# A change to a kernel

A Trainium2 kernel in Tile for eight cores. Each change is traced through the code before it is run; then its result is given, and at the end why.

## The inputs

From the reference program:

~~~python
kernel_name = 'mk_xattn_ffn_d1_seqx_r8_8a40aa'
~~~

The reference program's inputs, by name, type and shape, before any split over the cores:

~~~text
x: bfloat16 [4, 256, 128]
ctx_768: bfloat16 [4, 256, 96]
L0_xattn_q_w: bfloat16 [128, 128]
L0_xattn_q_b: bfloat16 [128]
L0_xattn_kv_w: bfloat16 [96, 256]
L0_xattn_kv_b: bfloat16 [256]
L0_xattn_proj_w: bfloat16 [128, 128]
L0_xattn_proj_b: bfloat16 [128]
L0_ffn_ln1_w: bfloat16 [128]
L0_ffn_ln2_w: bfloat16 [128]
L0_ffn_Wq: bfloat16 [128, 128]
L0_ffn_bq: bfloat16 [128]
L0_ffn_Wk: bfloat16 [128, 32]
L0_ffn_bk: bfloat16 [32]
L0_ffn_Wv: bfloat16 [128, 32]
L0_ffn_bv: bfloat16 [32]
L0_ffn_qn_w: bfloat16 [8]
L0_ffn_kn_w: bfloat16 [8]
L0_ffn_Wg: bfloat16 [8, 8]
L0_ffn_bg: bfloat16 [8]
L0_ffn_Wo: bfloat16 [128, 128]
L0_ffn_bo: bfloat16 [128]
L0_ffn_Wr: bfloat16 [128, 8]
L0_ffn_br: bfloat16 [8]
L0_ffn_W1: bfloat16 [8, 128, 512]
L0_ffn_b1: bfloat16 [8, 512]
L0_ffn_W2: bfloat16 [8, 256, 128]
L0_ffn_b2: bfloat16 [8, 128]
~~~

## The kernel

This version passes the check below. Lines that stand in the diff are not repeated here, as marked.

~~~python
# ... lines 1 to 4 stand in the diff
F32 = mybir.dt.float32
BF = mybir.dt.bfloat16
HF = mybir.dt.float16
U32 = mybir.dt.uint32
AF = mybir.ActivationFunctionType
OP = mybir.AluOpType
AX = mybir.AxisListType
NEG = -1.0e30
SC = 8.0 ** -0.5
def input_shard_spec():
    ab = ("core_a", "core_b")
    return {"x": (ab, "hbm", None), "ctx_768": (ab, None, None)}
def _core_table():
    inv = 1.0 / 10000.0 ** (np.arange(0, 8, 2, dtype=np.float32) / 8)
    t = np.arange(256, dtype=np.float32)
    f = t[:, None] * inv[None, :].astype(np.float32)
    c, s = np.cos(f), np.sin(f)
    tab = np.zeros((8, 128, 20), np.float32)
    for r in range(8):
        h = r % 2
        cc, ss = c[h * 128:(h + 1) * 128], s[h * 128:(h + 1) * 128]
        tab[r, :, 0:4] = cc
# ... lines 27 to 406 stand in the diff
~~~

## The check

Each version is built for the chip and then run in the instruction-level simulator with its race detector on. The run must end, and the outputs must be finite and agree with the reference within bounds. A version can fail by a data race, a semaphore race, a deadlock, NaN or inf, wrong values, a read of memory that it has not written, or a refusal by the build. The simulator fills memory that was never written with NaN and refuses most reads of bytes that still belong to an earlier tile. Tile gives a tile its slot at its first write; tiles of one tag take their slots in the order in which the code first writes them, while other ready work may be reordered; a deadlock over slots is found when the kernel is built.

## Change 1, to the kernel above

~~~diff
--- before.py
+++ after.py
@@ -1,4 +1,3 @@
-import math
 import numpy as np
 import concourse.bass as bass
 from concourse import mybir
@@ -27,380 +26,435 @@
         tab[r, :, 4:8] = cc
         tab[r, :, 8:12] = -ss
         tab[r, :, 12:16] = ss
-        tab[r, :, 16] = 0.0 if h else NEG
+        tab[r, :, 16] = float(h)
     return tab.reshape(8 * 128, 20)
-def _const_pack():
+def _small_pack():
     p = np.arange(128)
-    ident = np.eye(128, dtype=np.float32)
+    jm = ((p[:, None] // 8) % 4 == np.arange(4)[None, :]).astype(np.float32)
+    iota = np.tile(np.arange(8, dtype=np.float32), (128, 1))
+    return np.concatenate([jm, iota], axis=1)
+def _big_pack():
+    p = np.arange(128)
     causal = np.where(p[:, None] <= p[None, :], 0.0, NEG).astype(np.float32)
     block = (p[:, None] // 8 == p[None, :] // 8).astype(np.float32)
     e8 = np.zeros((128, 128), np.float32)
     e8[:8] = (np.arange(8)[:, None] == p[None, :] % 8)
-    jm = np.zeros((128, 128), np.float32)
-    jm[:4] = ((p[None, :] // 8) % 4 == np.arange(4)[:, None])
-    iota = np.tile(np.arange(8, dtype=np.float32), (128, 1))
-    delta = np.zeros((128, 512), np.float32)
-    for j in range(4):
-        delta[j, j * 128:(j + 1) * 128] = 1.0
-    return np.concatenate([ident, causal, block, e8, jm, delta, iota], axis=1)
+    return np.concatenate([causal, block, e8], axis=1)
 def kernel(tc, ins, outs):
     nc = tc.nc
+    with tc.sbuf_pool(name="sb", bufs=1) as sb, tc.psum_pool(name="ps", bufs=1) as ps:
+        with tc.manual_schedule():
+            _build(tc, nc, sb, ps, ins, outs)
+def _build(tc, nc, sb, ps, ins, outs):
     out = outs[0]
     W = lambda k: ins["L0_xattn_" + k]
     G = lambda k: ins["L0_ffn_" + k]
     row = lambda ap: ap[:].unsqueeze(0)
-    pack_np = _const_pack()
-    pack_d = nc.inline_tensor(pack_np, name="cpack")
+    col = lambda ap: ap[:].unsqueeze(1)
+    mm, tr = nc.tensor.matmul, nc.tensor.transpose
+    dve, act, pool = nc.vector, nc.scalar, nc.gpsimd
+    small_d = nc.inline_tensor(_small_pack(), name="csmall")
+    big_d = nc.inline_tensor(_big_pack(), name="cbig")
     core_d = nc.inline_tensor(_core_table(), name="ctab")
-    with tc.sbuf_pool(name="sb", bufs=1) as sb, tc.psum_pool(name="ps", bufs=1) as ps:
-        def T(shape, dt, name):
-            return sb.tile(shape, dt, name=name)
-        def PS(shape, dt, name, tag="mm", bufs=3):
-            return ps.tile(shape, dt, name=name, tag=tag, bufs=bufs)
-        pid = nc.sync.partition_id()
-        x_sb = T([128, 128], BF, "x_sb")
-        nc.sync.dma_start(out=x_sb[:], in_=ins["x"][:, :, :].rearrange("b n c -> (b n) c"))
-        ctx_sb = T([128, 2, 96], BF, "ctx_sb")
-        nc.sync.dma_start(out=ctx_sb[:], in_=ins["ctx_768"][:, :, :].rearrange("b (k p) c -> p (b k) c", p=128))
-        cp = T([128, pack_np.shape[1]], F32, "cp")
-        nc.sync.dma_start(out=cp[:], in_=pack_d[:, :])
-        wq = T([128, 128], BF, "wq")
-        nc.sync.dma_start(out=wq[:], in_=W("q_w")[:, :])
-        wkv = T([97, 256], BF, "wkv")
-        nc.sync.dma_start(out=wkv[0:96, :], in_=W("kv_w")[:, :])
-        nc.sync.dma_start(out=wkv[96:97, :], in_=row(W("kv_b")))
-        qb4 = T([4, 128], BF, "qb4")
-        nc.sync.dma_start(out=qb4[:], in_=row(W("q_b")).to_broadcast([4, 128]))
-        wp = T([128, 128], BF, "wp")
-        nc.sync.dma_start(out=wp[:], in_=W("proj_w")[:, :])
-        rows = T([1, 512], BF, "rows")
-        nc.sync.dma_start(out=rows[:, 0:128], in_=row(W("proj_b")))
-        nc.sync.dma_start(out=rows[:, 128:256], in_=row(G("ln1_w")))
-        nc.sync.dma_start(out=rows[:, 256:384], in_=row(G("bo")))
-        core = T([128, 20], F32, "core")
-        nc.sync.dma_start(out=core[:], in_=core_d[bass.ds(pid * 128, 128), :])
-        wqkv = T([128, 352], BF, "wqkv")
-        nc.sync.dma_start(out=wqkv[:, 0:128], in_=G("Wq")[:, :])
-        nc.sync.dma_start(out=wqkv[:, 128:160], in_=G("Wk")[:, :])
-        nc.sync.dma_start(out=wqkv[:, 160:192], in_=G("Wv")[:, :])
-        bqkv = T([1, 352], BF, "bqkv")
-        nc.sync.dma_start(out=bqkv[:, 0:128], in_=row(G("bq")))
-        nc.sync.dma_start(out=bqkv[:, 128:160], in_=row(G("bk")))
-        nc.sync.dma_start(out=bqkv[:, 160:192], in_=row(G("bv")))
-        qkn = T([128, 2, 8], BF, "qkn")
-        nc.sync.dma_start(out=qkn[:, 0, :], in_=row(G("qn_w")).to_broadcast([128, 8]))
-        nc.sync.dma_start(out=qkn[:, 1, :], in_=row(G("kn_w")).to_broadcast([128, 8]))
-        wg = T([8, 9], BF, "wg")
-        nc.sync.dma_start(out=wg[:, 0:8], in_=G("Wg")[:, :])
-        nc.sync.dma_start(out=wg[:, 8:9], in_=G("bg")[:].unsqueeze(1))
-        wo = T([128, 128], BF, "wo")
-        nc.sync.dma_start(out=wo[:], in_=G("Wo")[:, :])
-        ln2r = T([128, 128], BF, "ln2r")
-        nc.sync.dma_start(out=ln2r[:], in_=row(G("ln2_w")).to_broadcast([128, 128]))
-        ln2c = T([128, 1], BF, "ln2c")
-        nc.sync.dma_start(out=ln2c[:], in_=G("ln2_w")[:].unsqueeze(1))
-        wr = T([128, 8], BF, "wr")
-        nc.sync.dma_start(out=wr[:], in_=G("Wr")[:, :])
-        brB = T([128, 8], BF, "brB")
-        nc.sync.dma_start(out=brB[:], in_=row(G("br")).to_broadcast([128, 8]))
-        b1 = T([8, 512], BF, "b1")
-        nc.sync.dma_start(out=b1[:], in_=G("b1")[:, :])
-        b2 = T([8, 128], BF, "b2")
-        nc.sync.dma_start(out=b2[:], in_=G("b2")[:, :])
-        w1 = T([128, 8, 512], BF, "w1")
-        nc.sync.dma_start(out=w1[:], in_=G("W1")[:, :, :].rearrange("e d f -> d e f"))
-        w2 = T([128, 2, 8, 128], BF, "w2")
-        for k in range(2):
-            nc.sync.dma_start(out=w2[:, k, :, :], in_=G("W2")[:, k * 128:(k + 1) * 128, :].rearrange("e f d -> f e d"))
-        idf = cp[:, 0:128]
-        blk = cp[:, 256:384]
-        iota8 = cp[:, 1024:1032]
-        idb = T([128, 128], BF, "idb")
-        nc.vector.tensor_copy(idb[:], idf)
-        idh = T([128, 128], HF, "idh")
-        nc.gpsimd.tensor_copy(idh[:], idf)
-        half = T([128, 20], F32, "half")
-        nc.gpsimd.memset(half[:], -0.5)
-        wqm = T([128, 4, 4, 4, 8], BF, "wqm")
-        nc.gpsimd.memset(wqm[:], 0.0)
-        wq_v = wq[:].rearrange("c (g j d) -> c g j d", g=4, j=4)
+    def T(shape, dt, name):
+        return sb.tile(shape, dt, name=name)
+    def PS(shape, dt, name, tag):
+        return ps.tile(shape, dt, name=name, tag=tag, bufs=1)
+    def PSS(name):
+        return ps.tile([128, 2, 512], F32, name=name, tag="S", bufs=2)
+    sp = nc.sync.dma_start
+    x_sb = T([128, 128], BF, "x_sb")
+    sp(out=x_sb[:], in_=ins["x"][:, :, :].rearrange("b n c -> (b n) c"))
+    ctx_sb = T([128, 2, 96], BF, "ctx_sb")
+    act.dma_start(out=ctx_sb[:], in_=ins["ctx_768"][:, :, :].rearrange("b (k p) c -> p (b k) c", p=128))
+    wkv = T([97, 256], BF, "wkv")
+    sp(out=wkv[0:96, :], in_=W("kv_w")[:, :])
+    act.dma_start(out=wkv[96:97, :], in_=row(W("kv_b")))
+    wq = T([128, 128], BF, "wq")
+    sp(out=wq[:], in_=W("q_w")[:, :])
+    act.preload_act_table_set("natural_log_exp_and_others")
+    cs = T([128, 12], F32, "cs")
+    sp(out=cs[:], in_=small_d[:, :])
+    rows = T([1, 384], BF, "rows")
+    sp(out=rows[:, 256:384], in_=row(W("q_b")))
+    wp = T([128, 128], BF, "wp")
+    sp(out=wp[:], in_=W("proj_w")[:, :])
+    sp(out=rows[:, 0:128], in_=row(W("proj_b")))
+    wqkv = T([128, 192], BF, "wqkv")
+    sp(out=wqkv[:, 0:128], in_=G("Wq")[:, :])
+    sp(out=wqkv[:, 128:160], in_=G("Wk")[:, :])
+    sp(out=wqkv[:, 160:192], in_=G("Wv")[:, :])
+    ln1c = T([128, 1], BF, "ln1c")
+    sp(out=ln1c[:], in_=col(G("ln1_w")))
+    bB = T([128, 192], BF, "bB")
+    sp(out=bB[:, 0:128], in_=row(G("bq")).to_broadcast([128, 128]))
+    sp(out=bB[:, 128:160], in_=row(G("bk")).to_broadcast([128, 32]))
+    sp(out=bB[:, 160:192], in_=row(G("bv")).to_broadcast([128, 32]))
+    qkn = T([128, 2, 8], BF, "qkn")
+    sp(out=qkn[:, 0, :], in_=row(G("qn_w")).to_broadcast([128, 8]))
+    sp(out=qkn[:, 1, :], in_=row(G("kn_w")).to_broadcast([128, 8]))
+    pid = nc.sync.partition_id()
+    core = T([128, 20], F32, "core")
+    sp(out=core[:], in_=core_d[bass.ds(pid * 128, 128), :])
+    cb = T([128, 384], F32, "cb")
+    sp(out=cb[:], in_=big_d[:, :])
+    wg = T([8, 9], BF, "wg")
+    sp(out=wg[:, 0:8], in_=G("Wg")[:, :])
+    sp(out=wg[:, 8:9], in_=col(G("bg")))
+    wo = T([128, 128], BF, "wo")
+    sp(out=wo[:], in_=G("Wo")[:, :])
+    sp(out=rows[:, 128:256], in_=row(G("bo")))
+    ln2c = T([128, 1], BF, "ln2c")
+    sp(out=ln2c[:], in_=col(G("ln2_w")))
+    wr = T([128, 8], BF, "wr")
+    sp(out=wr[:], in_=G("Wr")[:, :])
+    brB = T([128, 8], BF, "brB")
+    sp(out=brB[:], in_=row(G("br")).to_broadcast([128, 8]))
+    w1 = T([128, 8, 512], BF, "w1")
+    sp(out=w1[:], in_=G("W1")[:, :, :].rearrange("e d f -> d e f"))
+    w2 = T([128, 2, 8, 128], BF, "w2")
+    for k in range(2):
+        sp(out=w2[:, k, :, :], in_=G("W2")[:, k * 128:(k + 1) * 128, :].rearrange("e f d -> f e d"))
+    b1 = T([8, 512], BF, "b1")
+    sp(out=b1[:], in_=G("b1")[:, :])
+    b2 = T([8, 128], BF, "b2")
+    sp(out=b2[:], in_=G("b2")[:, :])
+    idb = T([128, 128], BF, "idb")
+    idh = T([128, 128], HF, "idh")
+    idf = T([128, 128], F32, "idf")
+    ones = T([1, 128], BF, "ones")
+    oneh = T([128, 128], HF, "oneh")
+    onef = T([128, 128], BF, "onef")
+    pool.memset(onef[:], 1.0)
+    pool.affine_select(idb[:], onef[:], pattern=[[-1, 128]], compare_op=OP.is_equal, fill=0.0, base=0, channel_multiplier=1)
+    pool.memset(ones[:], 1.0)
+    ctxT = T([97, 256], BF, "ctxT")
+    pool.memset(ctxT[96:97, :], 1.0)
+    epsc = T([128, 4], F32, "epsc")
+    pool.memset(epsc[:, 0:1], 1e-5)
+    pool.memset(epsc[:, 1:2], 1e-11)
+    pool.memset(epsc[:, 2:3], 1e-6)
+    pool.tensor_copy(idh[:], idb[:])
+    pool.tensor_copy(idf[:], idb[:])
+    vA = T([128, 2, 16, 9], HF, "vA")
+    pool.memset(vA[:], 1.0)
+    vB = T([128, 2, 4, 9], HF, "vB")
+    pool.memset(vB[:], 1.0)
+    kz = T([128, 2, 4, 32], HF, "kz")
+    pool.memset(kz[:], 0.0)
+    qh = T([128, 152], HF, "qh")
+    pool.memset(qh[:, 128:152], 0.0)
+    pool.memset(oneh[:], 1.0)
+    jm = cs[:, 0:4]
+    iota8 = cs[:, 4:12]
+    def rsq(src, n, name, scale, eps):
+        a = T([128, n], F32, name + "_a")
+        act.activation(a[:], src, AF.Ln, scale=scale, bias=eps)
+        r = T([128, n], F32, name + "_r")
+        act.activation(r[:], a[:], AF.Exp, scale=-0.5)
+        return r
+    st0 = T([128, 6], F32, "st0")
+    dve.bn_stats(st0[:], x_sb[:])
+    mv0 = T([128, 2], F32, "mv0")
+    dve.bn_aggr(mv0[:], st0[:])
+    r0 = rsq(mv0[:, 1:2], 1, "r0", 1.0, epsc[:, 0:1])
+    xl = T([128, 128], HF, "xl")
+    dve.tensor_scalar(xl[:], x_sb[:], mv0[:, 0:1], r0[:], OP.subtract, OP.mult)
+    xc = T([128, 128], F32, "xc")
+    pool.tensor_scalar(xc[:], x_sb[:], mv0[:, 0:1], None, OP.subtract)
+    p_ct = PS([96, 256], BF, "p_ct", "m0")
+    for k in range(2):
+        tr(p_ct[:, k * 128:(k + 1) * 128], ctx_sb[:, k, :], idb[:])
+    act.copy(ctxT[0:96, :], p_ct[:])
+    p_xT = PS([128, 128], HF, "p_xT", "m1")
+    tr(p_xT[:], xl[:], idh[:])
+    p_k = [PS([128, 128], F32, f"p_k{k}", f"o{k}") for k in range(2)]
+    for k in range(2):
+        mm(p_k[k][:], wkv[:, 0:128], ctxT[:, k * 128:(k + 1) * 128], start=True, stop=True)
+    xlT = T([128, 128], HF, "xlT")
+    dve.tensor_copy(xlT[:], p_xT[:])
+    p_q = PS([128, 128], F32, "p_q", "m0")
+    mm(p_q[:], rows[:, 256:384], ones[:], start=True, stop=False)
+    mm(p_q[:], wq[:], xlT[:], start=False, stop=True)
+    kM = T([128, 2, 4, 128], HF, "kM")
+    for k in range(2):
         for j in range(4):
-            nc.gpsimd.tensor_copy(wqm[:, j, :, j, :], wq_v[:, :, j, :])
-        qbm = T([4, 128], BF, "qbm")
-        nc.gpsimd.tensor_tensor(qbm[:], qb4[:], cp[0:4, 512:640], OP.mult)
-        delta = T([4, 512], BF, "delta")
-        d0 = 640
-        nc.gpsimd.tensor_copy(delta[:], cp[0:4, d0:d0 + 512])
-        iota8 = cp[:, d0 + 512:d0 + 520]
-        caus = T([128, 128], BF, "caus")
-        nc.gpsimd.tensor_copy(caus[:], cp[:, 128:256])
-        e8 = T([8, 128], BF, "e8")
-        nc.gpsimd.tensor_copy(e8[:], cp[0:8, 384:512])
-        ones = T([1, 128], BF, "ones")
-        nc.gpsimd.memset(ones[:], 1.0)
-        onesc = T([128, 128], BF, "onesc")
-        nc.gpsimd.memset(onesc[:], 1.0)
-        ctxT = T([97, 256], BF, "ctxT")
-        nc.gpsimd.memset(ctxT[96:97, :], 1.0)
-        p_ct = PS([96, 256], BF, "p_ct")
-        for k in range(2):
-            nc.tensor.transpose(p_ct[:, k * 128:(k + 1) * 128], ctx_sb[:, k, :], idb[:])
-        nc.vector.tensor_copy(ctxT[0:96, :], p_ct[:])
-        p_k = PS([128, 256], F32, "p_k")
-        nc.tensor.matmul(p_k[:], wkv[:, 0:128], ctxT[:], start=True, stop=True)
-        kT = T([128, 256], HF, "kT")
-        nc.scalar.copy(kT[:], p_k[:])
-        vA = T([128, 2, 16, 9], HF, "vA")
-        nc.gpsimd.memset(vA[:], 1.0)
-        p_v = PS([128, 2, 128], F32, "p_v")
-        for k in range(2):
-            nc.tensor.matmul(p_v[:, k, :], ctxT[:, k * 128:(k + 1) * 128], wkv[:, 128:256], start=True, stop=True)
-            nc.vector.tensor_copy(vA[:, k, :, 0:8], p_v[:, k, :].rearrange("p (h d) -> p h d", d=8))
-        def ln_stats(src, name):
-            st = T([128, 6], F32, name + "_st")
-            nc.vector.bn_stats(st[:], src)
-            mv = T([128, 2], F32, name + "_mv")
-            nc.vector.bn_aggr(mv[:], st[:])
-            return mv
-        def rpow(src, name, mul, add):
-            n = src.shape[1]
-            a = T([128, n], F32, name + "_a")
-            nc.vector.tensor_scalar(a[:], src, mul, add, OP.mult, OP.add)
-            r = T([128, n], F32, name + "_r")
-            nc.gpsimd.tensor_tensor(r[:], a[:], half[:, 0:n], OP.pow)
-            return r
-        mv0 = ln_stats(x_sb[:], "ln0")
-        r0 = rpow(mv0[:, 1:2], "r0", 1.0, 1e-5)
-        xl = T([128, 128], HF, "xl")
-        nc.vector.tensor_scalar(xl[:], x_sb[:], mv0[:, 0:1], r0[:], OP.subtract, OP.mult)
-        p_xT = PS([128, 128], HF, "p_xT")
-        nc.tensor.transpose(p_xT[:], xl[:], idh[:])
-        xlT = T([128, 128], HF, "xlT")
-        nc.vector.tensor_copy(xlT[:], p_xT[:])
-        p_q = PS([128, 4, 128], F32, "p_q")
-        nc.tensor.matmul(p_q[:], qbm[:], delta[:].rearrange("k (j n) -> k j n", j=4), start=True, stop=False)
+            if j < 2:
+                act.activation(kM[:, k, j, :], p_k[k][:], AF.Copy, scale=jm[:, j:j + 1])
+        if k == 0:
+            for j in (2, 3):
+                dve.tensor_scalar(kM[:, k, j, :], p_k[k][:], jm[:, j:j + 1], None, OP.mult)
+            qT = T([128, 128], HF, "qT")
+            dve.tensor_copy(qT[:], p_q[:])
+        else:
+            for j in (2, 3):
+                dve.tensor_scalar(kM[:, k, j, :], p_k[k][:], jm[:, j:j + 1], None, OP.mult)
+    p_v = PS([128, 2, 128], F32, "p_v", "m1")
+    for k in range(2):
+        mm(p_v[:, k, :], ctxT[:, k * 128:(k + 1) * 128], wkv[:, 128:256], start=True, stop=True)
+    dve.tensor_copy(vA[:, :, :, 0:8], p_v[:].rearrange("p k (h d) -> p k h d", d=8))
+    P1 = T([128, 2, 16, 128], BF, "P1")
+    p_o = [PS([128, 8, 9], F32, f"p_o{a}", f"o{a}") for a in range(2)]
+    rl = T([128, 16], F32, "rl")
+    o1 = T([128, 16, 8], HF, "o1")
+    def s1(k, gp):
+        p_s = PSS(f"s{gp}{k}")
         for j in range(4):
-            nc.tensor.matmul(p_q[:, j, :], wqm[:, j].rearrange("c g j d -> c (g j d)"), xlT[:], start=False, stop=(j == 3))
-        qT = T([128, 4, 128], HF, "qT")
-        nc.vector.tensor_copy(qT[:, 0:2, :], p_q[:, 0:2, :])
-        nc.scalar.copy(qT[:, 2:4, :], p_q[:, 2:4, :])
-        P1 = T([128, 2, 16, 128], BF, "P1")
-        p_o = PS([128, 16, 9], F32, "p_o", tag="o", bufs=1)
-        for g in range(4):
-            for k in range(2):
-                p_s = PS([128, 4, 128], F32, f"s{g}{k}", tag="S", bufs=4)
-                nc.tensor.matmul(p_s[:], kT[32 * g:32 * g + 32, k * 128:(k + 1) * 128], qT[32 * g:32 * g + 32], start=True, stop=True)
-                nc.scalar.activation(P1[:, k, 4 * g:4 * g + 4, :], p_s[:], AF.Exp, scale=SC)
-        for h in range(16):
-            for k in range(2):
-                nc.tensor.matmul(p_o[:, h, :], P1[:, k, h, :], vA[:, k, h, :], start=(k == 0), stop=(k == 1))
-                rl = T([128, 16], F32, "rl")
-        nc.vector.reciprocal(rl[:], p_o[:, :, 8])
-        o1 = T([128, 16, 8], HF, "o1")
-        nc.vector.tensor_tensor(o1[:], p_o[:, :, 0:8], rl[:].unsqueeze(2).to_broadcast([128, 16, 8]), OP.mult)
-        p_oT = PS([128, 128], HF, "p_oT")
-        nc.tensor.transpose(p_oT[:], o1[:].rearrange("p h d -> p (h d)"), idh[:])
-        oT = T([128, 128], HF, "oT")
-        nc.vector.tensor_copy(oT[:], p_oT[:])
-        p_x1 = PS([128, 128], F32, "p_x1")
-        nc.tensor.matmul(p_x1[:], ones[:], rows[:, 0:128], start=True, stop=False)
-        nc.tensor.matmul(p_x1[:], oT[:], wp[:], start=False, stop=True)
-        x1 = T([128, 128], F32, "x1")
-        nc.vector.tensor_tensor(x1[:], p_x1[:], x_sb[:], OP.add)
-        mv1 = ln_stats(x1[:], "ln1")
-        r1 = rpow(mv1[:, 1:2], "r1", 1.0, 1e-5)
-        r2 = rpow(mv1[:, 1:2], "r2", 1.0 + 1e-6, 1e-11)
-        hh = T([128, 128], HF, "hh")
-        nc.vector.tensor_scalar(hh[:], x1[:], mv1[:, 0:1], r2[:], OP.subtract, OP.mult)
-        z = T([128, 128], F32, "z")
-        nc.vector.tensor_scalar(z[:], x1[:], mv1[:, 0:1], r1[:], OP.subtract, OP.mult)
-        p_l1 = PS([128, 1], F32, "p_l1")
-        nc.tensor.matmul(p_l1[:], rows[:, 128:256], ones[:, 0:1], start=True, stop=True)
-        ln1c = T([128, 1], F32, "ln1c")
-        nc.vector.tensor_copy(ln1c[:], p_l1[:])
-        p_hT = PS([128, 128], HF, "p_hT")
-        nc.tensor.transpose(p_hT[:], hh[:], idh[:])
-        hT = T([128, 128], HF, "hT")
-        nc.vector.tensor_scalar(hT[:], p_hT[:], ln1c[:], None, OP.mult)
-        sw_o = wqkv[:, 192:352].rearrange("c (h t d) -> c h t d", t=2, d=4)
-        sw_i = wqkv[:, 0:160].rearrange("c (h t d) -> c h t d", t=2, d=4)
-        bs_o = bqkv[:, 192:352].rearrange("c (h t d) -> c h t d", t=2, d=4)
-        bs_i = bqkv[:, 0:160].rearrange("c (h t d) -> c h t d", t=2, d=4)
-        for t in range(2):
-            nc.gpsimd.tensor_copy(sw_o[:, :, t, :], sw_i[:, :, 1 - t, :])
-            nc.gpsimd.tensor_copy(bs_o[:, :, t, :], bs_i[:, :, 1 - t, :])
-        qkf = T([128, 2, 8], F32, "qkf")
-        nc.gpsimd.tensor_copy(qkf[:], qkn[:])
-        rope = T([128, 2, 20, 8], F32, "rope")
-        for t in range(2):
-            tb = core[:, 8 * t:8 * t + 8].unsqueeze(1)
-            nc.gpsimd.tensor_tensor(rope[:, t, 0:16, :], tb.to_broadcast([128, 16, 8]), qkf[:, 0:1, :].to_broadcast([128, 16, 8]), OP.mult)
-            nc.gpsimd.tensor_tensor(rope[:, t, 16:20, :], tb.to_broadcast([128, 4, 8]), qkf[:, 1:2, :].to_broadcast([128, 4, 8]), OP.mult)
-        p_qkv = PS([128, 352], F32, "p_qkv")
-        nc.tensor.matmul(p_qkv[:], ones[:], bqkv[:], start=True, stop=False)
-        nc.tensor.matmul(p_qkv[:], hT[:], wqkv[:], start=False, stop=True)
-        sq = T([128, 160], F32, "sq")
-        nc.scalar.activation(sq[:], p_qkv[:, 0:160], AF.Square)
-        m1 = T([128, 160], F32, "m1")
-        nc.vector.tensor_tensor(m1[:], p_qkv[:, 0:160], rope[:, 0].rearrange("p h d -> p (h d)"), OP.mult)
-        m2 = T([128, 160], F32, "m2")
-        nc.vector.tensor_tensor(m2[:], p_qkv[:, 192:352], rope[:, 1].rearrange("p h d -> p (h d)"), OP.mult)
-        ssq = T([128, 20], F32, "ssq")
-        nc.vector.tensor_reduce(ssq[:], sq[:].rearrange("p (h d) -> p h d", d=8), AX.X, OP.add)
-        rn = rpow(ssq[:], "rn", 0.125, 1e-6)
-        m3 = T([128, 160], F32, "m3")
-        nc.vector.tensor_tensor(m3[:], m1[:], m2[:], OP.add)
-        qh = T([128, 16, 8], HF, "qh")
-        kh = T([128, 4, 4, 8], HF, "kh")
-        m3v = m3[:].rearrange("p (h d) -> p h d", d=8)
-        for j in range(4):
-            nc.vector.tensor_tensor(kh[:, :, j, :], m3v[:, 16:20], rn[:, 16:20].unsqueeze(2).to_broadcast([128, 4, 8]), OP.mult)
-        nc.vector.tensor_tensor(qh[:], m3v[:, 0:16], rn[:, 0:16].unsqueeze(2).to_broadcast([128, 16, 8]), OP.mult)
-        send = T([128, 160], HF, "send")
-        nc.scalar.copy(send[:, 128:160], p_qkv[:, 160:192])
-        p_kT = PS([128, 128], HF, "p_kT")
-        nc.tensor.transpose(p_kT[:], kh[:].rearrange("p g j d -> p (g j d)"), idh[:])
-        nc.scalar.copy(send[:, 0:128], p_kT[:])
-        every = T([128, 8, 160], HF, "every")
-        with tc.collective(replica_groups=[list(range(8))], shared_outs=[every[:]], sems=1) as cc:
-            (recv,) = cc.sems
-            inc = cc.remote_dma_broadcast_einops(every[:], send[:], remote_sem=recv, repeat="R p f -> S p R f")
-            cc.wait_inc(recv, inc, acquire=[every[:]])
-        pidv = nc.vector.partition_id()
-        oth = T([128, 160], HF, "oth")
-        nc.vector.tensor_copy(oth[:], every[:, bass.ds((pidv // 2) * 2, 1), :].rearrange("p o f -> p (o f)"))
-        p_qT = PS([128, 128], HF, "p_qT")
-        nc.tensor.transpose(p_qT[:], qh[:].rearrange("p h d -> p (h d)"), idh[:])
-        q2T = T([128, 4, 128], HF, "q2T")
-        jm = T([128, 4], F32, "jm")
-        p_jm = PS([128, 4], F32, "p_jm")
-        nc.tensor.matmul(p_jm[:], cp[0:4, 512:640], cp[0:4, 0:4], start=True, stop=True)
-        nc.vector.tensor_copy(jm[:], p_jm[:])
-        for j in range(4):
-            if j % 2 == 0:
-                nc.vector.tensor_scalar(q2T[:, j, :], p_qT[:], jm[:, j:j + 1], None, OP.mult)
-            else:
-                nc.scalar.activation(q2T[:, j, :], p_qT[:], AF.Copy, scale=jm[:, j:j + 1])
-        vB = T([128, 2, 4, 9], HF, "vB")
-        nc.gpsimd.memset(vB[:], 1.0)
-        nc.gpsimd.tensor_copy(vB[:, 0, :, 0:8], send[:, 128:160].rearrange("p (g d) -> p g d", d=8))
-        nc.gpsimd.tensor_copy(vB[:, 1, :, 0:8], oth[:, 128:160].rearrange("p (g d) -> p g d", d=8))
-        P2 = T([128, 2, 16, 128], BF, "P2")
-        for k in range(2):
-            src = send if k == 0 else oth
-            for g in range(4):
-                p_s = PS([128, 4, 128], F32, f"t{g}{k}", tag="S", bufs=4)
-                if k == 0:
-                    nc.tensor.matmul(p_s[:], idb[:], caus[:].unsqueeze(1).to_broadcast([128, 4, 128]), start=True, stop=False)
-                nc.tensor.matmul(p_s[:], src[32 * g:32 * g + 32, 0:128], q2T[32 * g:32 * g + 32], start=(k == 1), stop=True)
-                if k == 0:
-                    nc.scalar.activation(P2[:, k, 4 * g:4 * g + 4, :], p_s[:], AF.Exp, scale=SC)
-                else:
-                    nc.scalar.activation(P2[:, k, 4 * g:4 * g + 4, :], p_s[:], AF.Exp, scale=SC, bias=core[:, 16:17])
-        p_o2 = PS([128, 16, 9], F32, "p_o2", tag="o", bufs=1)
-        for h in range(16):
-            for k in range(2):
-                nc.tensor.matmul(p_o2[:, h, :], P2[:, k, h, :], vB[:, k, h // 4, :], start=(k == 0), stop=(k == 1))
-        rl2 = T([128, 16], F32, "rl2")
-        nc.vector.reciprocal(rl2[:], p_o2[:, :, 8])
-        o2 = T([128, 16, 8], HF, "o2")
-        nc.vector.tensor_tensor(o2[:], p_o2[:, :, 0:8], rl2[:].unsqueeze(2).to_broadcast([128, 16, 8]), OP.mult)
-        p_oT2 = PS([128, 128], HF, "p_oT2")
-        nc.tensor.transpose(p_oT2[:], o2[:].rearrange("p h d -> p (h d)"), idh[:])
-        oT2 = T([128, 128], HF, "oT2")
-        nc.vector.tensor_copy(oT2[:], p_oT2[:])
-        p_wg = PS([128, 9], F32, "p_wg")
-        nc.tensor.matmul(p_wg[:], e8[:], wg[:], start=True, stop=True)
-        wgb = T([128, 16, 8], HF, "wgb")
-        nc.vector.tensor_tensor(wgb[:], blk.rearrange("p (h d) -> p h d", d=8), p_wg[:, 0:8].unsqueeze(1).to_broadcast([128, 16, 8]), OP.mult)
-        bgh = T([128, 1], F32, "bgh")
-        nc.vector.tensor_scalar(bgh[:], p_wg[:, 8:9], 0.5, None, OP.mult)
-        wof = T([128, 128], BF, "wof")
-        nc.gpsimd.tensor_scalar(wof[:], wo[:], 0.5, None, OP.mult)
-        p_g = PS([128, 128], F32, "p_g")
-        nc.tensor.matmul(p_g[:], wgb[:].rearrange("p h d -> p (h d)"), oT2[:], start=True, stop=True)
-        th = T([128, 128], F32, "th")
-        nc.scalar.activation(th[:], p_g[:], AF.Tanh, scale=0.5, bias=bgh[:])
-        og = T([128, 128], HF, "og")
-        nc.vector.scalar_tensor_tensor(og[:], th[:], 1.0, oT2[:], OP.add, OP.mult)
-        p_x2 = PS([128, 128], F32, "p_x2")
-        nc.tensor.matmul(p_x2[:], ones[:], rows[:, 256:384], start=True, stop=False)
-        nc.tensor.matmul(p_x2[:], og[:], wof[:], start=False, stop=True)
-        x2 = T([128, 128], F32, "x2")
-        nc.vector.tensor_tensor(x2[:], p_x2[:], z[:], OP.add)
-        xs = T([128, 128], F32, "xs")
-        nc.gpsimd.tensor_tensor(xs[:], x2[:], x1[:], OP.add)
-        wrf = T([128, 8], F32, "wrf")
-        nc.gpsimd.tensor_tensor(wrf[:], wr[:], ln2c[:].to_broadcast([128, 8]), OP.mult)
-        junk = T([128, 128], F32, "junk")
-        ss2 = T([128, 1], F32, "ss2")
-        nc.scalar.activation(junk[:], x2[:], AF.Square, accum_out=ss2[:])
-        r3 = rpow(ss2[:], "r3", 1.0 / 128, 1e-6)
-        h2 = T([128, 128], BF, "h2")
-        nc.vector.scalar_tensor_tensor(h2[:], x2[:], r3[:], ln2r[:], OP.mult, OP.mult)
-        p_xT2 = PS([128, 128], F32, "p_xT2")
-        nc.tensor.transpose(p_xT2[:], x2[:], idf)
-        x2T = T([128, 128], F32, "x2T")
-        nc.vector.tensor_copy(x2T[:], p_xT2[:])
-        p_lg = PS([128, 8], F32, "p_lg")
-        nc.tensor.matmul(p_lg[:], x2T[:], wrf[:], start=True, stop=True)
-        lg = T([128, 8], F32, "lg")
-        nc.vector.scalar_tensor_tensor(lg[:], p_lg[:], r3[:], brB[:], OP.mult, OP.add)
-        mx = T([128, 8], F32, "mx")
-        nc.vector.max(mx[:], lg[:])
-        ix = T([128, 8], U32, "ix")
-        nc.vector.max_index(ix[:], mx[:], lg[:])
-        ixf = T([128, 1], F32, "ixf")
-        nc.vector.tensor_copy(ixf[:], ix[:, 0:1])
-        oh = T([128, 8], F32, "oh")
-        nc.vector.tensor_scalar(oh[:], iota8, ixf[:], None, OP.is_equal)
-        ohb = T([128, 8], BF, "ohb")
-        nc.gpsimd.tensor_copy(ohb[:], oh[:])
-        D = T([128, 8, 128], BF, "D")
+            for gg in range(2):
+                g = 2 * gp + gg
+                sl = slice(32 * g, 32 * g + 32)
+                mm(p_s[:, gg, j * 128:(j + 1) * 128], kM[sl, k, j, :], qT[sl, :], start=True, stop=True)
+        act.activation(P1[:, k, 8 * gp:8 * gp + 8, :].rearrange("p h n -> p (h n)"), p_s[:].rearrange("p a f -> p (a f)"), AF.Exp, scale=SC)
+    def pv(po, P, V, k, gp):
+        for h in range(8):
+            mm(po[gp][:, h, :], P[:, k, 8 * gp + h, :], V(k, 8 * gp + h), start=(k == 0), stop=(k == 1))
+    def norm_heads(po, r, o, gp):
+        a = 8 * gp
+        dve.reciprocal(r[:, a:a + 8], po[gp][:, :, 8])
+        dve.tensor_tensor(o[:, a:a + 8, :], po[gp][:, :, 0:8], r[:, a:a + 8].unsqueeze(2).to_broadcast([128, 8, 8]), OP.mult)
+    v1 = lambda k, h: vA[:, k, h, :]
+    s1(0, 0)
+    s1(0, 1)
+    s1(1, 0)
+    pv(p_o, P1, v1, 0, 0)
+    s1(1, 1)
+    pv(p_o, P1, v1, 0, 1)
+    pv(p_o, P1, v1, 1, 0)
+    wps = T([128, 1], F32, "wps")
+    wpm = T([128, 1], F32, "wpm")
+    wpc = T([128, 128], HF, "wpc")
+    pbs = T([1, 1], F32, "pbs")
+    pbm = T([1, 1], F32, "pbm")
+    pbc = T([1, 128], HF, "pbc")
+    for w_, s_, m_, c_ in ((wp[:], wps, wpm, wpc), (rows[:, 0:128], pbs, pbm, pbc)):
+        dve.tensor_reduce(s_[:], w_, AX.X, OP.add)
+        dve.tensor_scalar(m_[:], s_[:], 1.0 / 128, None, OP.mult)
+        dve.tensor_scalar(c_[:], w_, m_[:], None, OP.subtract)
+    p_x1 = PS([128, 128], F32, "p_x1", "m0")
+    mm(p_x1[:], oneh[0:1, :], pbc[:], start=True, stop=False)
+    mm(p_x1[:], idf[:], xc[:], start=False, stop=False)
+    p_x1T = PS([128, 128], F32, "p_x1T", "m1")
+    mm(p_x1T[:], pbc[:], oneh[0:1, :], start=True, stop=False)
+    mm(p_x1T[:], xc[:], idf[:], start=False, stop=False)
+    norm_heads(p_o, rl, o1, 0)
+    pv(p_o, P1, v1, 1, 1)
+    ln1f = T([128, 1], F32, "ln1f")
+    pool.tensor_copy(ln1f[:], ln1c[:])
+    wl = T([128, 192], HF, "wl")
+    pool.tensor_scalar(wl[:], wqkv[:], ln1f[:], None, OP.mult)
+    qkf = T([128, 2, 8], F32, "qkf")
+    pool.tensor_scalar(qkf[:, 0, :], qkn[:, 0, :], SC, None, OP.mult)
+    pool.tensor_copy(qkf[:, 1, :], qkn[:, 1, :])
+    rope = T([128, 2, 20, 8], HF, "rope")
+    for t in range(2):
+        tb = core[:, 8 * t:8 * t + 8].unsqueeze(1)
+        pool.tensor_tensor(rope[:, t, 0:16, :], tb.to_broadcast([128, 16, 8]), qkf[:, 0:1, :].to_broadcast([128, 16, 8]), OP.mult)
+        pool.tensor_tensor(rope[:, t, 16:20, :], tb.to_broadcast([128, 4, 8]), qkf[:, 1:2, :].to_broadcast([128, 4, 8]), OP.mult)
+    caus = T([128, 128], BF, "caus")
+    pool.tensor_copy(caus[:], cb[:, 0:128])
+    vF = T([128, 4, 9], HF, "vF")
+    pool.tensor_copy(vF[:, :, 8], core[:, 16:17].to_broadcast([128, 4]))
+    blk = cb[:, 128:256]
+    e8 = T([8, 128], BF, "e8")
+    pool.tensor_copy(e8[:], cb[0:8, 256:384])
+    wof = T([128, 128], BF, "wof")
+    pool.tensor_scalar(wof[:], wo[:], 0.5, None, OP.mult)
+    ln2f = T([128, 1], F32, "ln2f")
+    pool.tensor_copy(ln2f[:], ln2c[:])
+    wrf = T([128, 8], F32, "wrf")
+    pool.tensor_scalar(wrf[:], wr[:], ln2f[:], None, OP.mult)
+    norm_heads(p_o, rl, o1, 1)
+    p_oT = PS([128, 128], HF, "p_oT", "o0")
+    tr(p_oT[:], o1[:].rearrange("p h d -> p (h d)"), idh[:])
+    oT = T([128, 128], HF, "oT")
+    dve.tensor_copy(oT[:], p_oT[:])
+    mm(p_x1[:], oT[:], wpc[:], start=False, stop=True)
+    mm(p_x1T[:], wpc[:], oT[:], start=False, stop=True)
+    junk = T([128, 128], F32, "junk")
+    var = T([128, 1], F32, "var")
+    act.activation(junk[:], p_x1[:], AF.Square, scale=128.0 ** -0.5, accum_out=var[:])
+    x1T = T([128, 128], HF, "x1T")
+    dve.tensor_copy(x1T[:], p_x1T[:])
+    r2 = rsq(var[:], 1, "r2", 1.0 + 1e-6, epsc[:, 1:2])
+    r1 = rsq(var[:], 1, "r1", 1.0, epsc[:, 0:1])
+    p_qkv = PS([128, 192], F32, "p_qkv", "o1")
+    mm(p_qkv[:], x1T[:], wl[:], start=True, stop=True)
+    p_t0 = [PSS(f"t{gp}0") for gp in range(2)]
+    for gp in range(2):
+        for gg in range(2):
+            mm(p_t0[gp][:, gg, :].rearrange("p (j n) -> p j n", j=4), idb[:], caus[:].unsqueeze(1).to_broadcast([128, 4, 128]), start=True, stop=False)
+    qs = T([128, 160], HF, "qs")
+    dve.scalar_tensor_tensor(qs[:], p_qkv[:, 0:160], r2[:], bB[:, 0:160], OP.mult, OP.add)
+    sq = T([128, 160], F32, "sq")
+    dve.tensor_tensor(sq[:], qs[:], qs[:], OP.mult)
+    ssq = T([128, 20], F32, "ssq")
+    dve.tensor_reduce(ssq[:], sq[:].rearrange("p (h d) -> p h d", d=8), AX.X, OP.add)
+    rn = rsq(ssq[:], 20, "rn", 0.125, epsc[:, 2:3])
+    z = T([128, 128], F32, "z")
+    act.activation(z[:], p_x1[:], AF.Copy, scale=r1[:])
+    m1 = T([128, 20, 8], HF, "m1")
+    m2 = T([128, 20, 8], HF, "m2")
+    m3 = T([128, 20, 8], HF, "m3")
+    qsv = qs[:].rearrange("p (h d) -> p h d", d=8)
+    dve.tensor_tensor(m1[:], qsv, rope[:, 0], OP.mult)
+    dve.tensor_tensor(m2[:, :, 0:4], qsv[:, :, 4:8], rope[:, 1, :, 0:4], OP.mult)
+    dve.tensor_tensor(m2[:, :, 4:8], qsv[:, :, 0:4], rope[:, 1, :, 4:8], OP.mult)
+    send = T([128, 64], HF, "send")
+    dve.scalar_tensor_tensor(send[:, 32:64], p_qkv[:, 160:192], r2[:], bB[:, 160:192], OP.mult, OP.add)
+    dve.tensor_tensor(m3[:], m1[:], m2[:], OP.add)
+    rnk = rn[:, 16:20].unsqueeze(2).to_broadcast([128, 4, 8])
+    dve.tensor_tensor(send[:, 0:32].rearrange("p (g d) -> p g d", d=8), m3[:, 16:20], rnk, OP.mult)
+    dve.tensor_tensor(kz[:, 0, :, 0:8], m3[:, 16:20], rnk, OP.mult)
+    dve.tensor_tensor(qh[:, 0:128].rearrange("p (h d) -> p h d", d=8), m3[:, 0:16], rn[:, 0:16].unsqueeze(2).to_broadcast([128, 16, 8]), OP.mult)
+    every = T([128, 8, 64], HF, "every")
+    with tc.collective(replica_groups=[list(range(8))], shared_outs=[every[:]], sems=1) as cc:
+        (recv,) = cc.sems
+        inc = cc.remote_dma_broadcast_einops(every[:], send[:], remote_sem=recv, repeat="R p f -> S p R f")
+        cc.wait_inc(recv, inc, acquire=[every[:]])
+    pool.tensor_copy(vB[:, 0, :, 0:8], send[:, 32:64].rearrange("p (g d) -> p g d", d=8))
+    p_kT = PS([128, 128], HF, "p_kT", "o0")
+    tr(p_kT[:], kz[:, 0].rearrange("p g d -> p (g d)"), idh[:])
+    kT2 = T([128, 2, 128], HF, "kT2")
+    act.copy(kT2[:, 0, :], p_kT[:])
+    q4T = T([128, 4, 128], HF, "q4T")
+    p_q4 = [PS([128, 2, 128], HF, f"p_q4{a}", ("m1", "o1")[a]) for a in range(2)]
+    for a in range(2):
+        for b in range(2):
+            j = 2 * a + b
+            tr(p_q4[a][:, b, :], qh[:, 8 * j:8 * j + 128], idh[:])
+    dve.tensor_copy(q4T[:, 0:2, :], p_q4[0][:])
+    act.copy(q4T[:, 2:4, :], p_q4[1][:])
+    P2 = T([128, 2, 16, 128], BF, "P2")
+    def e2(k, gp, p_s):
+        act.activation(P2[:, k, 8 * gp:8 * gp + 8, :].rearrange("p h n -> p (h n)"), p_s[:].rearrange("p a f -> p (a f)"), AF.Exp)
+    for gp in range(2):
+        for a in range(2):
+            for gg in range(2):
+                g = 2 * gp + gg
+                sl = slice(32 * g, 32 * g + 8)
+                mm(p_t0[gp][:, gg, a * 256:(a + 1) * 256], kT2[sl, 0, :], q4T[sl, 2 * a:2 * a + 2, :], start=False, stop=True)
+        e2(0, gp, p_t0[gp])
+    pidv = dve.partition_id()
+    slot = bass.ds((pidv // 2) * 2, 1)
+    dve.tensor_copy(kz[:, 1, :, 0:8], every[:, slot, 0:32].rearrange("p o (g d) -> p (o g) d", d=8))
+    dve.tensor_scalar(vF[:, :, 0:8], every[:, slot, 32:64].rearrange("p o (g d) -> p (o g) d", d=8), core[:, 16:17], None, OP.mult)
+    p_kR = PS([128, 128], HF, "p_kR", "m1")
+    tr(p_kR[:], kz[:, 1].rearrange("p g d -> p (g d)"), idh[:])
+    dve.tensor_copy(kT2[:, 1, :], p_kR[:])
+    def s2(gp):
+        p_s = PSS(f"t{gp}1")
+        for gg in range(2):
+            g = 2 * gp + gg
+            sl = slice(32 * g, 32 * g + 8)
+            mm(p_s[:, gg, :], kT2[sl, 1, :], q4T[sl, :, :], start=True, stop=True)
+        e2(1, gp, p_s)
+    p_o2 = [PS([128, 8, 9], F32, f"p_o2{a}", f"o{a}") for a in range(2)]
+    rl2 = T([128, 16], F32, "rl2")
+    o2 = T([128, 16, 8], HF, "o2")
+    v2 = lambda k, h: (vB[:, 0, h // 4, :] if k == 0 else vF[:, h // 4, :])
+    s2(0)
+    pv(p_o2, P2, v2, 0, 0)
+    s2(1)
+    pv(p_o2, P2, v2, 0, 1)
+    pv(p_o2, P2, v2, 1, 0)
+    p_wg = PS([128, 9], F32, "p_wg", "m1")
+    mm(p_wg[:], e8[:], wg[:], start=True, stop=True)
+    wgb = T([128, 16, 8], HF, "wgb")
+    dve.tensor_tensor(wgb[:], blk.rearrange("p (h d) -> p h d", d=8), p_wg[:, 0:8].unsqueeze(1).to_broadcast([128, 16, 8]), OP.mult)
+    bgh = T([128, 1], F32, "bgh")
+    dve.tensor_scalar(bgh[:], p_wg[:, 8:9], 0.5, None, OP.mult)
+    p_x2 = PS([128, 128], F32, "p_x2", "m0")
+    mm(p_x2[:], ones[:], rows[:, 128:256], start=True, stop=False)
+    mm(p_x2[:], idf[:], z[:], start=False, stop=False)
+    p_x2T = PS([128, 128], F32, "p_x2T", "m1")
+    mm(p_x2T[:], rows[:, 128:256], ones[:], start=True, stop=False)
+    mm(p_x2T[:], z[:], idf[:], start=False, stop=False)
+    norm_heads(p_o2, rl2, o2, 0)
+    pv(p_o2, P2, v2, 1, 1)
+    warm = T([128, 1], F32, "warm")
+    act.activation(warm[:], P2[:, 1, 15, 127:128], AF.Tanh)
+    norm_heads(p_o2, rl2, o2, 1)
+    p_oT2 = PS([128, 128], HF, "p_oT2", "o0")
+    tr(p_oT2[:], o2[:].rearrange("p h d -> p (h d)"), idh[:])
+    oT2 = T([128, 128], HF, "oT2")
+    dve.tensor_copy(oT2[:], p_oT2[:])
+    p_g = PS([128, 128], F32, "p_g", "o1")
+    mm(p_g[:], wgb[:].rearrange("p h d -> p (h d)"), oT2[:], start=True, stop=True)
+    th = T([128, 128], F32, "th")
+    act.activation(th[:], p_g[:], AF.Tanh, scale=0.5, bias=bgh[:])
+    og = T([128, 128], HF, "og")
+    dve.scalar_tensor_tensor(og[:], th[:], 1.0, oT2[:], OP.add, OP.mult)
+    mm(p_x2[:], og[:], wof[:], start=False, stop=True)
+    mm(p_x2T[:], wof[:], og[:], start=False, stop=True)
+    ms = T([128, 1], F32, "ms")
+    junk2 = T([128, 128], F32, "junk2")
+    act.activation(junk2[:], p_x2[:], AF.Square, scale=128.0 ** -0.5, accum_out=ms[:])
+    x2T = T([128, 128], F32, "x2T")
+    dve.tensor_copy(x2T[:], p_x2T[:])
+    r3 = T([128, 1], F32, "r3")
+    pool.tensor_scalar(r3[:], ms[:], 1e-6, -0.5, OP.add, OP.pow)
+    p_lg = PS([128, 8], F32, "p_lg", "o0")
+    mm(p_lg[:], x2T[:], wrf[:], start=True, stop=True)
+    p_y = PS([128, 128], F32, "p_y", "o1")
+    mm(p_y[:], ones[:], rows[:, 0:128], start=True, stop=False)
+    mm(p_y[:], ones[:], rows[:, 128:256], start=False, stop=False)
+    mm(p_y[:], idb[:], x_sb[:], start=False, stop=False)
+    mm(p_y[:], oT[:], wp[:], start=False, stop=False)
+    mm(p_y[:], idf[:], z[:], start=False, stop=False)
+    mm(p_y[:], og[:], wof[:], start=False, stop=False)
+    lg = T([128, 8], F32, "lg")
+    dve.scalar_tensor_tensor(lg[:], p_lg[:], r3[:], brB[:], OP.mult, OP.add)
+    h2 = T([128, 128], HF, "h2")
+    act.activation(h2[:], p_x2[:], AF.Copy, scale=r3[:])
+    mx = T([128, 8], F32, "mx")
+    dve.max(mx[:], lg[:])
+    ix = T([128, 8], U32, "ix")
+    dve.max_index(ix[:], mx[:], lg[:])
+    oh = T([128, 8], HF, "oh")
+    dve.tensor_tensor(oh[:], iota8, ix[:, 0:1].to_broadcast([128, 8]), OP.is_equal)
+    D = T([128, 8, 128], HF, "D")
+    def diag(a, b):
+        dve.tensor_tensor(D[:, a:b, :], idh[:].unsqueeze(1).to_broadcast([128, b - a, 128]), oh[:, a:b].unsqueeze(2).to_broadcast([128, b - a, 128]), OP.mult)
+    diag(0, 4)
+    diag(4, 8)
+    p_ot = PS([8, 128], F32, "p_ot", "o0")
+    mm(p_ot[:], oh[:], idh[:], start=True, stop=True)
+    ohT = T([8, 128], BF, "ohT")
+    act.copy(ohT[:], p_ot[:])
+    hm = T([128, 8, 128], HF, "hm")
+    p_h = PSS("p_h")
+    for a in range(2):
+        mm(p_h[:, a, :], h2[:], D[:, 4 * a:4 * a + 4, :], start=True, stop=True)
+    dve.tensor_scalar(hm[:, 0:4, :].rearrange("p e n -> p (e n)"), p_h[:, 0, :], ln2f[:], None, OP.mult)
+    act.activation(hm[:, 4:8, :].rearrange("p e n -> p (e n)"), p_h[:, 1, :], AF.Copy, scale=ln2f[:])
+    p_m = PSS("p_m")
+    for a in range(2):
+        mm(p_m[:, a, :], oneh[:], D[:, 4 * a:4 * a + 4, :], start=True, stop=True)
+    mB = T([128, 8, 128], HF, "mB")
+    act.activation(mB[:].rearrange("p e n -> p (e n)"), p_m[:].rearrange("p a f -> p (a f)"), AF.Copy, scale=0.5)
+    mm(p_y[:], ohT[:], b2[:], start=False, stop=False)
+    am = T([128, 2, 8, 128], HF, "am")
+    p_u = [PS([128, 2, 128], F32, f"p_u{k}", f"m{k}") for k in range(2)]
+    t2 = T([128, 2, 128], F32, "t2")
+    ac = T([128, 2, 128], HF, "ac")
+    for k in range(2):
+        for c in range(2):
+            f0 = 256 * c + 128 * k
+            mm(p_u[k][:, c, :], b1[:, f0:f0 + 128], ohT[:], start=True, stop=False)
+            for e in range(8):
+                mm(p_u[k][:, c, :], w1[:, e, f0:f0 + 128], hm[:, e, :], start=False, stop=(e == 7))
+        act.activation(t2[:, k, :], p_u[k][:, 1, :], AF.Tanh, scale=0.5)
+        dve.scalar_tensor_tensor(ac[:, k, :], t2[:, k, :], 1.0, p_u[k][:, 0, :], OP.add, OP.mult)
+        for a in range(2):
+            dve.tensor_tensor(am[:, k, 4 * a:4 * a + 4, :], mB[:, 4 * a:4 * a + 4, :], ac[:, k:k + 1, :].to_broadcast([128, 4, 128]), OP.mult)
+    for k in range(2):
         for e in range(8):
-            if e % 2 == 0:
-                nc.vector.tensor_scalar(D[:, e, :], idb[:], oh[:, e:e + 1], None, OP.mult)
-            else:
-                nc.scalar.activation(D[:, e, :], idb[:], AF.Copy, scale=oh[:, e:e + 1])
-        p_ot = PS([8, 128], F32, "p_ot")
-        nc.tensor.matmul(p_ot[:], ohb[:], idb[:], start=True, stop=True)
-        ohT = T([8, 128], BF, "ohT")
-        nc.scalar.copy(ohT[:], p_ot[:])
-        hm = T([128, 8, 128], BF, "hm")
-        for a in range(2):
-            p_h = PS([128, 4, 128], F32, f"p_h{a}", tag="S", bufs=4)
-            nc.tensor.matmul(p_h[:], h2[:], D[:, 4 * a:4 * a + 4, :], start=True, stop=True)
-            if a == 0:
-                nc.vector.tensor_copy(hm[:, 0:4, :], p_h[:])
-            else:
-                nc.scalar.copy(hm[:, 4:8, :], p_h[:])
-        p_u = PS([128, 512], F32, "p_u")
-        nc.tensor.matmul(p_u[:], ohT[:], b1[:], start=True, stop=False)
-        for e in range(8):
-            nc.tensor.matmul(p_u[:], hm[:, e, :], w1[:, e, :], start=False, stop=(e == 7))
-        t2 = T([128, 256], F32, "t2")
-        nc.scalar.activation(t2[:], p_u[:, 256:512], AF.Tanh, scale=0.5)
-        act = T([128, 256], BF, "act")
-        nc.vector.scalar_tensor_tensor(act[:], t2[:], 1.0, p_u[:, 0:256], OP.add, OP.mult)
-        am = T([128, 2, 8, 128], BF, "am")
-        p_y = PS([128, 128], F32, "p_y")
-        nc.tensor.matmul(p_y[:], ohT[:], b2[:], start=True, stop=False)
-        for k in range(2):
-            for a in range(2):
-                p_a = PS([128, 4, 128], F32, f"p_a{k}{a}", tag="S", bufs=4)
-                nc.tensor.matmul(p_a[:], act[:, k * 128:(k + 1) * 128], D[:, 4 * a:4 * a + 4, :], start=True, stop=True)
-                if a == 0:
-                    nc.vector.tensor_scalar(am[:, k, 0:4, :], p_a[:], 0.5, None, OP.mult)
-                else:
-                    nc.scalar.activation(am[:, k, 4:8, :], p_a[:], AF.Copy, scale=0.5)
-        for k in range(2):
-            for e in range(8):
-                nc.tensor.matmul(p_y[:], am[:, k, e, :], w2[:, k, e, :], start=False, stop=(k == 1 and e == 7))
-        res = T([128, 128], BF, "res")
-        nc.vector.tensor_tensor(res[:], p_y[:], xs[:], OP.add)
-        fin = T([128, 8, 128], BF, "fin")
-        with tc.collective(replica_groups=[list(range(8))], shared_outs=[fin[:]], sems=1) as cc:
-            (recv,) = cc.sems
-            inc = cc.remote_dma_broadcast_einops(fin[:], res[:], remote_sem=recv, repeat="R p f -> S p R f")
-            cc.wait_inc(recv, inc, acquire=[fin[:]])
-        nc.sync.dma_start(out=out[:, :, :].rearrange("b (h p) c -> p (b h) c", p=128), in_=fin[:])
+            mm(p_y[:], am[:, k, e, :], w2[:, k, e, :], start=False, stop=(k == 1 and e == 7))
+    res = T([128, 128], BF, "res")
+    dve.tensor_copy(res[:], p_y[:])
+    fin = T([128, 8, 128], BF, "fin")
+    with tc.collective(replica_groups=[list(range(8))], shared_outs=[fin[:]], sems=1) as cc:
+        (recv,) = cc.sems
+        inc = cc.remote_dma_broadcast_einops(fin[:], res[:], remote_sem=recv, repeat="R p f -> S p R f")
+        cc.wait_inc(recv, inc, acquire=[fin[:]])
+    nc.sync.dma_start(out=out[:, :, :].rearrange("b (h p) c -> p (b h) c", p=128), in_=fin[:])
~~~

### Trace

1. The hunks in order.
- Head: the `math` import goes. Table column 16 becomes `float(h)`, and the constant pack splits into `_small_pack` (12 columns) and `_big_pack` (384 columns).
- `kernel`: `_build` now runs inside `tc.manual_schedule()`.
- Loads: several queue orders change, two loads move to `act`, and `bB` and `ln1c` are new. The identities come from `affine_select`.
- PSUM: tags `m0`, `m1`, `o0`, `o1` have one slot each, and `S` has two slots of `[128, 2, 512]` F32.
- Cross attention: masked keys `kM`, two output tiles `p_o[a]` of `[128, 8, 9]`, and `pv` called per (k, gp).
- Projection and qkv: centred weights, `p_x1`, `p_x1T`, `rsq` through Ln and Exp.
- Self attention: `send` is `[128, 64]`, keys are in `kz`/`kT2`, queries in `q4T`, and the partner mask moves from the exp bias to `vF`.
- Experts: one-hot `D`, `mB`, `p_u[k]`, and a long `p_y` group. The final collective keeps its form.

2. PSUM space. Each small tag takes one 2 KiB bank, so four banks. An `S` tile is 2*512*4 = 4096 bytes, two banks, twice: four banks. The total is exactly 8, which fits.

3. Does a one-slot tag get rewritten before its old tile's last read in program order? `m0` holds `p_ct`, `p_q`, `p_x1`, `p_x2`, `p_u0`; `z` reads `p_x1` before `p_x2` starts, and `h2` reads `p_x2` before `p_u0`. `m1` holds `p_xT`, `p_v`, `p_x1T`, `p_q40`, `p_kR`, `p_wg`, `p_x2T`, `p_u1`, each copied out before the next. `o0` holds `p_k0`, `p_o0`, `p_oT`, `p_kT`, `p_o20`, `p_oT2`, `p_lg`, `p_ot`; `lg` precedes `p_ot`. `o1` holds `p_k1`, `p_o1`, `p_qkv`, `p_q41`, `p_o21`, `p_g`, `p_y`; `th` precedes `p_y`. No slot cycle is found.

4. The `S` ring: `s00`, `s10`, `s01`, `s11`, `t00`, `t10`, `t01`, `t11`, `p_h`, `p_m`. The third tile needs the exp of the first, which precedes it, and `t01` follows `e2(0, 0)`. This closes by the order of the lines.

5. New reads. `qh[:, 128:152]` is zeroed, and the last transpose slice is 24:152, inside 152 columns. `kz` is zeroed before its 8-wide writes. `vF[:, :, 8]` comes from `core`, and columns 0:8 from the gathered data. `ctxT[96:97]` and `vA`'s ninth column are memset to 1. `epsc` column 3 is unwritten but never read. Every byte that is read has a writer.

6. Query alignment. Row 32g of transpose j is `qh` column 32g + 8j, which is head 4g + j. For g = 3, j = 3 that is head 15. `kT2[32g:32g+8]` holds group g. They match.

7. Do the open groups in `p_t0` disturb each other? Each `start=True` write covers one full bank of 512 columns for one `gg`; the later halves use `start=False`, and no other start enters that bank. The bits stay set, so the causal term is kept.

8. Does `pv` keep its partial sums? The line is `mm(po[gp][:, h, :], ..., start=(k == 0), stop=(k == 1))` with h as the only loop, so all eight heads of k = 0 are issued before k = 1. The removed code looped `for h` outside `for k`, finishing each head before the next start. All of `[128, 8, 9]` F32 is 288 bytes in one bank, and the output covers all 128 partitions, hence all four quadrants.

9. Run for gp = 0, k = 0. At h = 0, the start clears the bank, writes columns 0..8 and sets their bits. At h = 1, the start clears the whole bank's bits again, including those of columns 0..8, and sets 9..17. At h = 4, only 36..44 remain set. At h = 7, only 63..71 remain set. The Trainium skill (PSUM, Partial Sum Buffer) says that a `first_mm` matmul clears the bits of the whole 2 KiB bank in the quadrants written, keeping the data, and that a later matmul without it overwrites where the bit is clear.

10. Then k = 1, `start=False`. At h = 0, the bits are clear, so the k = 0 sum is overwritten. The same holds at h = 3 and up to h = 6. At h = 7, the bits are set, so it adds. In cross attention seven of every eight heads therefore attend only to context rows 128..255. The ninth column is also overwritten, so the division stays finite: a wrong but finite `o1`.

11. Could an intervening matmul restore the bits? Between `pv(p_o, P1, v1, 0, 0)` and `pv(p_o, P1, v1, 1, 0)` come `s1(1, 1)` in an `S` bank and `pv(..., 0, 1)` in bank `o1`. Neither touches `o0`. The order on TensorE is fixed, so the loss happens on every schedule.

12. What does the same pattern do in self attention? `v2` takes `vF` for k = 1. The table now gives column 16 as `float(h)`, with h = r % 2. On cores 0, 2, 4, 6 it is 0.0, so `vF[:, :, 8]` is 0 and `vF[:, :, 0:8]` is data times 0, also 0. The exp of the unmasked k = 1 scores is finite, so the k = 1 product is exactly 0 in all nine columns.

13. With the k = 0 value overwritten for heads 0..6 and 8..14, `po[gp][:, :, 8]` is 0 there. `dve.reciprocal` gives inf, and `dve.tensor_tensor(o[...], po[...][:, :, 0:8], r[...], OP.mult)` forms 0 * inf = NaN. On odd cores `vF` is nonzero, so values are wrong but finite. The NaN enters `o2`, its transpose product, `p_g` and `p_x2`.

14. Remaining places. In `p_u[k]`, the c = 0 group ends with `e == 7` before c = 1 starts, so clearing its bits costs nothing. `p_x1`, `p_x1T`, `p_x2`, `p_x2T` and `p_y` each have one start and sit in separate banks. The gather destinations `every` and `fin` are each read after `wait_inc(..., acquire=...)`. Pool operands are all in SBUF.

15. Weighing. The certain fault is the repeated start in `pv`. By the PSUM page's rule its first effect on the values is finite error in cross attention, while even cores come to 1/0 and 0 * inf in the second attention. The forecast is NaN, ahead of plain wrong values.

Verdict before the run: it produces NaN or inf (chance of passing: 8 in 100).

### Result

The version was refused by the build.

~~~text
AssertionError: tensor_scalar on nc.gpsimd: op0=add and op1=pow must each be one of bypass, add, subtract, mult, max, min, is_equal, is_gt, is_ge, is_le, is_lt, the Pool engine's TENSOR_SCALAR op set (neuron-cc: NCC_IXCG966 "Instruction engine check failed (Pool)"; a bit-vector op pair is a Vector-engine-only form there, NCC_IBIR766). not_equal and the bit-vector ops run on nc.vector.tensor_scalar; divide, pow, mod and abs_max on neither engine's tensor_scalar
~~~

## Trying a fix

The message refuses one `tensor_scalar` on `nc.gpsimd` whose op0 is add and op1 is pow. Change 1 brought it in with `pool.tensor_scalar(r3[:], ms[:], 1e-6, -0.5, OP.add, OP.pow)`; its ops are the message's pair. The removed `rpow` raised to the power with a Pool `tensor_tensor` against a -0.5 tile, which built. No other printed `tensor_scalar` names pow. The repair can supply add, then pow, outside `tensor_scalar`: `epsc` column 2 holds 1e-6 and its unwritten column 3 can hold -0.5. Pool keeps the step; `rsq` would bring Ln and Exp back after Tanh.

Steps 8 to 13 name a second fault, hidden by the refusal: the repeated start in `pv`. One start per bank, at h = 0 of k = 0, is given with this patch.

~~~diff
--- before.py
+++ after.py
@@ -135,4 +135,5 @@
     pool.memset(epsc[:, 1:2], 1e-11)
     pool.memset(epsc[:, 2:3], 1e-6)
+    pool.memset(epsc[:, 3:4], -0.5)
     pool.tensor_copy(idh[:], idb[:])
     pool.tensor_copy(idf[:], idb[:])
@@ -208,5 +209,5 @@
     def pv(po, P, V, k, gp):
         for h in range(8):
-            mm(po[gp][:, h, :], P[:, k, 8 * gp + h, :], V(k, 8 * gp + h), start=(k == 0), stop=(k == 1))
+            mm(po[gp][:, h, :], P[:, k, 8 * gp + h, :], V(k, 8 * gp + h), start=(k == 0 and h == 0), stop=(k == 1))
     def norm_heads(po, r, o, gp):
         a = 8 * gp
@@ -393,5 +394,7 @@
     dve.tensor_copy(x2T[:], p_x2T[:])
     r3 = T([128, 1], F32, "r3")
-    pool.tensor_scalar(r3[:], ms[:], 1e-6, -0.5, OP.add, OP.pow)
+    r3a = T([128, 1], F32, "r3a")
+    pool.tensor_tensor(r3a[:], ms[:], epsc[:, 2:3], OP.add)
+    pool.tensor_tensor(r3[:], r3a[:], epsc[:, 3:4], OP.pow)
     p_lg = PS([128, 8], F32, "p_lg", "o0")
     mm(p_lg[:], x2T[:], wrf[:], start=True, stop=True)
~~~

Pool now forms the power by the `tensor_tensor` that the earlier kernel used, from two written columns, at 32 more bytes per partition. In `pv` the first matmul clears the bank, heads 1 to 7 of k = 0 overwrite on clear bits, and k = 1 adds. Lines after `r3` were never reached by the build; the comparison of F32 `iota8` with U32 `ix` is the main open risk. A pass is likelier than not. Chance of passing: 72 in 100.

The patched version stopped with an error in the simulator.

~~~text
concourse.bass_interp.WorkerFailure: Worker process crashed during simulation: 1 (exit code 1), 2 (exit code 1), 3 (exit code 1), 4 (exit code 1), 5 (exit code 1), 6 (exit code 1), 7 (exit code 1), 8 (exit code 1)
Worker 1 raised RuntimeError: I-290: start=False matmul into p_o0_229 outside an open accumulation group in that PSUM bank (none started, already stopped, or the data belongs to another group): missing start=True?
(The other workers' errors are in this exception's `raised`, and on stderr.)
~~~

### A second try, on top of the first

The first fault is gone: the build passes the power step. The first patch fell short in `pv`. `p_o0` is `p_o[0]`, written only there. At k = 1, h = 0 already stops while heads 1 to 7 still add. The message lists the second case, as "already stopped". A repair can open one group over all 72 columns and stop it once. A product with a zero row as the start does so and keeps the k = 0 calls early; the removed `p_q` had this form, stopping only at its last slice. `p_t0` has the same early stop at a = 0, mended to a = 1.

~~~diff
--- before.py
+++ after.py
@@ -144,4 +144,6 @@
     kz = T([128, 2, 4, 32], HF, "kz")
     pool.memset(kz[:], 0.0)
+    zr = T([1, 72], HF, "zr")
+    pool.memset(zr[:], 0.0)
     qh = T([128, 152], HF, "qh")
     pool.memset(qh[:, 128:152], 0.0)
@@ -208,6 +210,8 @@
         act.activation(P1[:, k, 8 * gp:8 * gp + 8, :].rearrange("p h n -> p (h n)"), p_s[:].rearrange("p a f -> p (a f)"), AF.Exp, scale=SC)
     def pv(po, P, V, k, gp):
+        if k == 0:
+            mm(po[gp][:].rearrange("p h d -> p (h d)"), oneh[0:1, :], zr[:], start=True, stop=False)
         for h in range(8):
-            mm(po[gp][:, h, :], P[:, k, 8 * gp + h, :], V(k, 8 * gp + h), start=(k == 0 and h == 0), stop=(k == 1))
+            mm(po[gp][:, h, :], P[:, k, 8 * gp + h, :], V(k, 8 * gp + h), start=False, stop=(k == 1 and h == 7))
     def norm_heads(po, r, o, gp):
         a = 8 * gp
@@ -334,5 +338,5 @@
                 g = 2 * gp + gg
                 sl = slice(32 * g, 32 * g + 8)
-                mm(p_t0[gp][:, gg, a * 256:(a + 1) * 256], kT2[sl, 0, :], q4T[sl, 2 * a:2 * a + 2, :], start=False, stop=True)
+                mm(p_t0[gp][:, gg, a * 256:(a + 1) * 256], kT2[sl, 0, :], q4T[sl, 2 * a:2 * a + 2, :], start=False, stop=(a == 1))
         e2(0, gp, p_t0[gp])
     pidv = dve.partition_id()
~~~

The zero start writes all 72 columns of each output bank and sets their bits, so both k add onto zero, and one stop comes at h = 7 of k = 1. Each `p_t0` bank likewise stops once. The new row takes 160 bytes per partition and no PSUM. Stages after the first attention have not run yet, so wrong values or a race there remain possible; a pass is still likelier. Chance of passing: 76 in 100.

The patched version passed the check.

The pass confirms the separate add and power, and the zero start with one stop per output bank. The patched version was not run on a chip. It cures both faults and keeps the early k = 0 calls, for three more Pool instructions than change 1 and four matmuls that write zeros. The zero start, the single stop in `pv` and the `p_t0` edit were not tested apart.

## Why change 1 failed

The first rule comes from the build's message: both ops of a Pool `tensor_scalar` must be in its set, whatever the schedule or values. By the same message `pow` is allowed in the `tensor_scalar` of neither Pool nor Vector. Before the change, `rpow` kept its multiply and add in a Vector `tensor_scalar` and took the power in a Pool `tensor_tensor`.

The second rule is the Trainium skill's (PSUM, Partial Sum Buffer): a matmul with `first_mm` clears the written bits of the whole bank in the quadrants it writes, so groups that are open together on the same quadrants of one bank cannot each have their own start. The loop with `h` outside `k` closed each head before the next start. One start on the first head alone agrees with that page, which has later groups overwrite where the bits are clear. The simulator's check asks for more of the matmuls here: one without a start must fall in an open group. A start over every column that is later added to, with one stop at the end, meets both. By that page the second try leaves the sums on a chip as the first try made them; it is there for the simulator's check.

The trace in hindsight. Step 14 went wrong. Its line "Pool operands are all in SBUF" checked the memory of Pool operands and left out their ops. The same step was also wrong that the five tiles sit in separate banks: `p_x1` and `p_x2` take the one slot of `m0` in turn, and `p_x1T` and `p_x2T` that of `m1`. This does no harm, because the earlier tile of each pair is read out before the later one starts. The diff gave the warning: the new `r3` line is the only `pow` left, and the only one fused into a `tensor_scalar`.

Step 15 therefore ranked a run-time NaN first, though a build refusal precedes any value. What steps 8 to 13 say of the repeated starts agrees with the PSUM page's rule, but the NaN predicted from them was not run: the first try had already changed the starts in `pv`.

To carry over. When a change writes a `tensor_scalar` on Pool, check each op against that instruction's allowed set, not only the operands' memory. A `pow` that the old code kept in a Pool `tensor_tensor` is a sign to do so. When sums on the same quadrants of one PSUM bank stay open together, do not give each its own start. One start over all their columns with one stop at the end keeps to the chip's rule and passed the simulator's check here.
